# Conditioning stage reworked from two halves to four quarters: gathers, id registers, PSUM use, the h copy and split, and expert 0's first products

A Trainium2 kernel in raw Bass, reviewed for correctness before it was run.

## The reference

~~~python
import numpy as np
import jax
import jax.numpy as jnp
def _softmax(x, axis=-1):
    return jax.nn.softmax(x, axis=axis)
def _gelu(x):
    return jax.nn.gelu(x, approximate=True)
def _silu(x):
    return jax.nn.silu(x)
def _sigmoid(x):
    return jax.nn.sigmoid(x)
def _layernorm(x, axis=-1, eps=1e-05):
    m = jnp.mean(x, axis=axis, keepdims=True)
    v = jnp.var(x, axis=axis, keepdims=True)
    return (x - m) / jnp.sqrt(v + eps)
def _scatter_add(tgt, idx, src, axis=0):
    return tgt.at[idx].add(src)
def _segment_sum(src, seg, n):
    return jax.ops.segment_sum(src, seg, n)
kernel_name = 'mk_adaln_ffn_d1_seqx_r8_d677cd'
def setup_inputs(seed: int=0):
    np.random.seed(seed)
    _w = jnp.asarray
    def _rec_inputs():
        import jax
        import jax.numpy as jnp
        _rk = jax.random.key(seed)
        x = -0.0003929 + 0.9999 * jax.random.normal(jax.random.fold_in(_rk, 1), (32, 32, 128), jnp.float32)
        _lenS = 32 - jax.random.randint(jax.random.fold_in(_rk, 7), (32,), 0, max(1, 32 // 4) + 1, jnp.int32)
        _lenS2 = 32 - jax.random.randint(jax.random.fold_in(_rk, 8), (32,), 0, max(1, 32 // 4) + 1, jnp.int32)
        itok_B_0_63 = jax.random.randint(jax.random.fold_in(_rk, 11), (32,), 0, 64, jnp.int32)
        return (x, itok_B_0_63)
    x, itok_B_0_63 = _rec_inputs()
    def _L0_cond_setup():
        import jax, jax.numpy as jnp
        import numpy as np
        NUM_CATEGORIES = 64
        INPUT_DIM = 128
        HIDDEN_DIM = 128
        B = 32
        S = 64
        key = jax.random.key(seed)
        kx, kc, kw = jax.random.split(key, 3)
        x = jax.random.normal(kx, (B, S, INPUT_DIM), dtype=jnp.float32)
        cat_ids = jax.random.randint(kc, (B,), 0, NUM_CATEGORIES, dtype=jnp.int32)
        W = 0.02 * jax.random.normal(kw, (NUM_CATEGORIES, INPUT_DIM, HIDDEN_DIM), dtype=jnp.float32)
        b = jnp.zeros((NUM_CATEGORIES, HIDDEN_DIM), dtype=jnp.float32)
        return {'x': x, 'cat_ids': cat_ids, 'W': W, 'b': b}
    _L0_cond_all = _L0_cond_setup()
    _L0_cond_in = {k: v for k, v in _L0_cond_all.items() if k in ('W', 'b')}
    del _L0_cond_all
    def _L0_ffn_setup():
        import jax, jax.numpy as jnp
        import numpy as np
        SWIGLU_ALPHA = 1.702
        SWIGLU_LIMIT = 7.0
        TOP_K = 4
        key = jax.random.key(seed)
        k = jax.random.split(key, 5)
        B, S, D, E, I = (2, 128, 128, 8, 256)
        return {'hidden_states': jax.random.normal(k[0], (B, S, D), dtype=jnp.float32), 'router_weight': jax.random.normal(k[1], (E, D), dtype=jnp.float32) * 0.02, 'router_bias': jnp.zeros((E,), dtype=jnp.float32), 'gate_up_proj': jax.random.normal(k[2], (E, 2 * I, D), dtype=jnp.float32) * 0.02, 'gate_up_proj_bias': jnp.zeros((E, 2 * I), dtype=jnp.float32), 'down_proj': jax.random.normal(k[3], (E, D, I), dtype=jnp.float32) * 0.02, 'down_proj_bias': jnp.zeros((E, D), dtype=jnp.float32)}
    _L0_ffn_all = _L0_ffn_setup()
    _L0_ffn_in = {k: v for k, v in _L0_ffn_all.items() if k in ('router_weight', 'router_bias', 'gate_up_proj', 'gate_up_proj_bias', 'down_proj', 'down_proj_bias')}
    del _L0_ffn_all
    return {'x': x, 'itok_B_0_63': itok_B_0_63, 'L0_cond_W': _L0_cond_in['W'], 'L0_cond_b': _L0_cond_in['b'], 'L0_ffn_router_weight': _L0_ffn_in['router_weight'], 'L0_ffn_router_bias': _L0_ffn_in['router_bias'], 'L0_ffn_gate_up_proj': _L0_ffn_in['gate_up_proj'], 'L0_ffn_gate_up_proj_bias': _L0_ffn_in['gate_up_proj_bias'], 'L0_ffn_down_proj': _L0_ffn_in['down_proj'], 'L0_ffn_down_proj_bias': _L0_ffn_in['down_proj_bias']}
def reference(x, itok_B_0_63, L0_cond_W, L0_cond_b, L0_ffn_router_weight, L0_ffn_router_bias, L0_ffn_gate_up_proj, L0_ffn_gate_up_proj_bias, L0_ffn_down_proj, L0_ffn_down_proj_bias):
    import jax
    import jax.numpy as jnp
    def _L0_cond_ref(x, cat_ids, W, b):
        import jax, jax.numpy as jnp
        import numpy as np
        NUM_CATEGORIES = 64
        INPUT_DIM = 128
        HIDDEN_DIM = 128
        B = 32
        S = 64
        selected_W = W[cat_ids]
        selected_b = b[cat_ids]
        out = jnp.einsum('bsd,bdh->bsh', x, selected_W) + selected_b[:, None, :]
        return out
    def _L0_ffn_ref(hidden_states, router_weight, router_bias, gate_up_proj, gate_up_proj_bias, down_proj, down_proj_bias):
        import jax, jax.numpy as jnp
        import numpy as np
        SWIGLU_ALPHA = 1.702
        SWIGLU_LIMIT = 7.0
        TOP_K = 4
        B, S, D = hidden_states.shape
        E = router_weight.shape[0]
        x = hidden_states.reshape(-1, D)
        N = x.shape[0]
        logits = x @ router_weight.T + router_bias
        topk_logits, topk_idx = jax.lax.top_k(logits, TOP_K)
        topk_w = jax.nn.softmax(topk_logits.astype(jnp.float32), axis=-1)
        combine = jnp.zeros((N, E), dtype=jnp.float32)
        combine = combine.at[jnp.arange(N)[:, None], topk_idx].set(topk_w)
        gate_up = jnp.einsum('nd,ejd->nej', x, gate_up_proj) + gate_up_proj_bias
        gate, up = jnp.split(gate_up, 2, axis=-1)
        gate = jnp.minimum(gate, SWIGLU_LIMIT)
        up = jnp.clip(up, -SWIGLU_LIMIT, SWIGLU_LIMIT)
        act = (up + 1.0) * gate * jax.nn.sigmoid(SWIGLU_ALPHA * gate)
        out = jnp.einsum('nei,edi->ned', act, down_proj) + down_proj_bias
        y = jnp.einsum('ned,ne->nd', out, combine.astype(out.dtype))
        return y.reshape(B, S, D)
    x = x + _L0_ffn_ref(_L0_cond_ref(x, itok_B_0_63, L0_cond_W, L0_cond_b), L0_ffn_router_weight, L0_ffn_router_bias, L0_ffn_gate_up_proj, L0_ffn_gate_up_proj_bias, L0_ffn_down_proj, L0_ffn_down_proj_bias)
    return x
_drawn_inputs = setup_inputs
def setup_inputs(seed=0):
    import zlib
    import numpy as np
    out = dict(_drawn_inputs(seed))
    spreads = {'L0_cond_b': (0.0, 0.362),
     'L0_ffn_router_bias': (0.0, 0.1),
     'L0_ffn_gate_up_proj_bias': (0.0, 0.8),
     'L0_ffn_down_proj_bias': (0.0, 0.1)}
    factors = {'L0_ffn_gate_up_proj': 8.0, 'L0_ffn_down_proj': 6.111}
    for name, (base, spread) in spreads.items():
        noise = np.random.default_rng([zlib.crc32(name.encode()), seed]).standard_normal(out[name].shape)
        drawn = base * np.exp(spread * noise) if base else spread * noise
        out[name] = jnp.asarray(drawn.astype(out[name].dtype))
    for name, factor in factors.items():
        out[name] = (out[name] * factor).astype(out[name].dtype)
    return out
~~~

## The kernel before

This version passed the check below.

~~~python
import concourse.bass as bass
from concourse import mybir
from contextlib import ExitStack
F32 = mybir.dt.float32
F32R = mybir.dt.float32r
BF16 = mybir.dt.bfloat16
I32 = mybir.dt.int32
ALU = mybir.AluOpType
ACT = mybir.ActivationFunctionType
AX_X = mybir.AxisListType.X
P = 128
ALPHA = 1.702
LIMIT = 7.0
TOP_K = 4
WARM_UP = 10
FILL = [[0, 5, 3, 2], [1, 1, 1, 1]]
WHILE_SPLIT = 5
def adaln_moe_ffn_kernel(
    nc: bass.Bass,
    x_t: bass.AP,
    cat_ids: bass.AP,
    cond_w: bass.AP,
    params: bass.AP,
    gate_up_w: bass.AP,
    down_w: bass.AP,
    out_t: bass.AP,
):
    D, N = x_t.shape
    C = cond_w.shape[0]
    B = cat_ids.shape[1]
    S = N // B
    E = gate_up_w.shape[0]
    I2 = gate_up_w.shape[2]
    KT = I2 // 2 // P
    J = 2 * KT
    HALF = 512
    NH = N // HALF
    BH = HALF // S
    T = N // P
    TH = T // NH
    Q = NH * KT
    GH = BH // 4
    GROUPS = NH * GH
    SHARE = [{"sp": [2, 1, 1, 1], "act": [1, 2, 1, 1], "pool": [1, 1, 2, 2]},
             {"sp": [2, 2, 2, 2], "act": [0, 0, 0, 0], "pool": [2, 2, 2, 2]}]
    QUEUES = ("sp", "act", "pool")
    assert D == P and N == NH * HALF and NH == 2 and KT == 2 and E % 2 == 0 and E >= 6 and BH % 4 == 0
    def of(e, times, plus=0):
        if isinstance(e, int):
            return times * e + plus
        k, c = e
        return k * (2 * times) + (times * c + plus)
    def after(e, more):
        return e + more if isinstance(e, int) else (e[0], e[1] + more)
    with ExitStack() as ctx:
        def sb(name, shape, dt=F32):
            return ctx.enter_context(nc.sbuf_tensor(name, shape, dt))
        def pb(name, shape):
            return ctx.enter_context(nc.psum_tensor(name, shape, F32))
        def sem(name):
            return ctx.enter_context(nc.semaphore(name))
        y = sb("y", [P, N])
        w_sel = sb("w_sel", [P, B, D])
        cat_bc = sb("cat_bc", [C, B], I32)
        cat_f = sb("cat_f", [C, B])
        onehot = sb("onehot", [C, B])
        prm = sb("prm", [P, params.shape[1]])
        idle = sb("idle", [P, HALF], BF16)
        act_bias = sb("act_bias", [P, E, J])
        bias_now = sb("bias_now", [P, 2, J])
        h = sb("h", [P, N])
        h_hi = sb("h_hi", [P, N], F32R)
        h_lo = sb("h_lo", [P, N], F32R)
        gu_raw = sb("gu_raw", [P, 2, I2])
        gu_hi = [sb(f"gu_hi{i}", [P, I2], F32R) for i in range(2)]
        gu_lo = [sb(f"gu_lo{i}", [P, I2], F32R) for i in range(2)]
        dn = [sb(f"dn{i}", [P, KT * D]) for i in range(2)]
        gate = sb("gate", [P, 2, HALF])
        up = sb("up", [P, 2, HALF])
        z = sb("z", [P, 2, Q, HALF])
        scaled = sb("scaled", [P, NH, HALF])
        lg = sb("lg", [P, NH, TH, E])
        gap = sb("gap", [P, TH, E, E])
        before = sb("before", [P, TH, E, E])
        rank = sb("rank", [P, TH, E])
        top = sb("top", [P, TH])
        shifted = sb("shifted", [P, NH, TH, E])
        minus_one = sb("minus_one", [P, 1])
        table_probe = sb("table_probe", [P, 1])
        silu_s = sb("silu_s", [P, NH, TH, E])
        rest = sb("rest", [P, TH, E])
        inv_rest = sb("inv_rest", [P, TH, E])
        expd = sb("expd", [P, TH, E])
        kept = sb("kept", [P, TH, E])
        denom = sb("denom", [P, TH])
        rdenom = sb("rdenom", [P, TH])
        comb = sb("comb", [P, NH, TH, E])
        comb_t = sb("comb_t", [E, N])
        comb_bc = sb("comb_bc", [P, E, N])
        gate_ps = pb("gate_ps", [P, 2, HALF])
        up_ps = pb("up_ps", [P, 2, HALF])
        down_ps = pb("down_ps", [P, NH, HALF])
        misc_ps = pb("misc_ps", [P, 2, HALF])
        lg_ps = misc_ps[:, 0, 0:TH * E].rearrange("p (t e) -> p t e", e=E)
        cuts = [0]
        for width in (E, E * J, E, E, D, P, E * E, 1):
            cuts.append(cuts[-1] + width)
        router_w, gub, dnb, rb, cond_b, ident, least_gap, row_no = (
            prm[:, a:b] for a, b in zip(cuts, cuts[1:]))
        gub = gub.rearrange("p (e j) -> p e j", j=J)
        cond_b = cond_b[0:C, :]
        least_gap = least_gap.rearrange("p (e j) -> p e j", e=E)
        row_no = row_no[0:C, :]
        x_loaded = [sem(f"x_loaded{i}") for i in range(NH)]
        w_loaded = [sem(f"w_loaded{i}") for i in range(GROUPS)]
        w_loaded_pool = [sem(f"w_loaded_pool{i}") for i in range(GROUPS)]
        prm_loaded = sem("prm_loaded")
        cat_loaded = sem("cat_loaded")
        gu_loaded = [sem(f"gu_loaded{i}") for i in range(2)]
        dn_loaded = [sem(f"dn_loaded{i}") for i in range(2)]
        comb_loaded = [[sem(f"comb_loaded{half}_{i}") for i in range(2)] for half in range(NH)]
        out_stored = sem("out_stored")
        idle_ready = sem("idle_ready")
        minus_one_ready = sem("minus_one_ready")
        onehot_ready = sem("onehot_ready")
        biases_ready = sem("biases_ready")
        hps_ready = sem("hps_ready")
        hi_ready = sem("hi_ready")
        lo_ready = sem("lo_ready")
        logits_ready = sem("logits_ready")
        shifted_ready = sem("shifted_ready")
        silu_ready = sem("silu_ready")
        rank_ready = sem("rank_ready")
        comb_ready = sem("comb_ready")
        combt_ready = sem("combt_ready")
        combt_copied = sem("combt_copied")
        bias_placed = sem("bias_placed")
        w_hi_ready = sem("w_hi_ready")
        w_lo_ready = sem("w_lo_ready")
        gate_ready = sem("gate_ready")
        up_ready = sem("up_ready")
        gate_done = sem("gate_done")
        up_done = sem("up_done")
        up_clamped = sem("up_clamped")
        z_done = sem("z_done")
        down_step = sem("down_step")
        down_read = [sem(f"down_read{half}") for half in range(NH)]
        y_added = sem("y_added")
        dve_step = sem("dve_step")
        block = ctx.enter_context(nc.Block())
        def batches(half, queue, g):
            first = half * BH + sum(sum(SHARE[half][other]) for other in QUEUES[:QUEUES.index(queue)])
            counts = SHARE[half][queue]
            return range(first + sum(counts[:g]), first + sum(counts[:g + 1]))
        def load_ids(engine, regs, half, queue):
            first = batches(half, queue, 0)[0]
            count = sum(SHARE[half][queue])
            for i in range(0, count, 4):
                n = min(4, count - i)
                engine.load(regs[i:i + n], cat_ids[0:1, first + i:first + i + n])
        def gather(engine, regs, half, g, queue, loaded):
            first = batches(half, queue, 0)[0]
            for b in batches(half, queue, g):
                c = engine.snap(regs[b - first], min_val=0, max_val=C - 1)
                engine.dma_start(w_sel[:, b:b + 1, :],
                                 cond_w[bass.ds(c, 1), :, :].rearrange("c d k -> d c k")
                                 ).then_inc(loaded[half * GH + g], 16)
        @block.sync
        def _(sp):
            regs = [sp.alloc_register(f"sp_id{i}") for i in range(max(sum(share["sp"]) for share in SHARE))]
            def load_gate_up(e, slot):
                sp.dma_start(gu_raw[:, slot, :],
                             gate_up_w[bass.ds(of(e, 1), 1), :, :].rearrange("e d j -> d (e j)")
                             ).then_inc(gu_loaded[slot], 16)
            def load_down(e, slot):
                sp.dma_start(dn[slot][:, :], down_w[bass.ds(of(e, 1), 1), :, :].rearrange("e p n -> p (e n)")
                             ).then_inc(dn_loaded[slot], 16)
            def load_comb(e, half):
                sl = slice(half * HALF, (half + 1) * HALF)
                sp.dma_start(comb_bc[:, e, sl], comb_t[e:e + 1, sl].unsqueeze(1).to_broadcast([1, P, HALF])
                             ).then_inc(comb_loaded[half][e % 2], 16)
            sp.dma_start(prm[:, :], params).then_inc(prm_loaded, 16)
            for half in range(NH):
                load_ids(sp, regs, half, "sp")
                for g in range(GH):
                    gather(sp, regs, half, g, "sp", w_loaded)
                    if half == 0 and g == 0:
                        load_gate_up(0, 0)
            load_gate_up(1, 1)
            load_down(0, 0)
            load_down(1, 1)
            def reload_gate_up(e, slot):
                sp.wait_ge(w_lo_ready, of(e, 1, -1))
                load_gate_up(e, slot)
            def reload_down(e, slot):
                sp.wait_ge(down_step, of(e, Q, -Q))
                load_down(e, slot)
            reload_gate_up(2, 0)
            reload_gate_up(3, 1)
            for half in range(NH):
                sp.wait_ge(combt_copied, half + 1)
                load_comb(0, half)
                load_comb(1, half)
            for e in range(2, E):
                for half in range(NH):
                    sp.wait_ge(comb_loaded[half][e % 2], 16 * (e // 2))
                    load_comb(e, half)
            with sp.Fori(0, E // 2 - 2) as k:
                for slot in range(2):
                    reload_down((k, 2 + slot), slot)
                    reload_gate_up((k, 4 + slot), slot)
            for slot in range(2):
                reload_down(E - 2 + slot, slot)
            for half in range(NH):
                sp.wait_ge(y_added, NH * (E - 1) + half + 1)
                sp.dma_start(out_t[:, half * HALF:(half + 1) * HALF],
                             y[:, half * HALF:(half + 1) * HALF]).then_inc(out_stored, 16)
            sp.wait_ge(out_stored, 16 * NH)
        def split_hi(act, e, slot):
            act.wait_ge(gu_loaded[slot], of(e, 8, 16 - 8 * slot))
            nc.scalar.copy(gu_hi[slot][:, :], gu_raw[:, slot, :]).then_inc(w_hi_ready, 1)
            nc.scalar.copy(bias_now[:, slot, :], act_bias[:, bass.ds(of(e, 1), 1), :].rearrange("p e j -> p (e j)")
                           ).then_inc(bias_placed, 1)
        @block.scalar
        def _(act):
            regs = [act.alloc_register(f"act_id{i}") for i in range(sum(SHARE[0]["act"]))]
            act.dma_start(y[:, 0:HALF], x_t[:, 0:HALF]).then_inc(x_loaded[0], 16)
            load_ids(act, regs, 0, "act")
            for g in range(GH):
                gather(act, regs, 0, g, "act", w_loaded)
            act.wait_ge(minus_one_ready, 1)
            nc.scalar.activation(table_probe[:, :], minus_one[:, :], ACT.Silu)
            act.dma_start(y[:, HALF:N], x_t[:, HALF:N]).then_inc(x_loaded[1], 16)
            def copy_h(half):
                act.wait_ge(hps_ready, half + 1)
                nc.scalar.copy(h[:, half * HALF:(half + 1) * HALF], down_ps[:, half, :]).then_inc(down_read[half], 1)
            def router_silu(half):
                act.wait_ge(shifted_ready, half + 1)
                nc.scalar.activation(silu_s[:, half], shifted[:, half], ACT.Silu, bias=minus_one[:, 0:1]
                                     ).then_inc(silu_ready, 1)
            def copy_comb(half):
                act.wait_ge(combt_ready, half + 1)
                nc.scalar.copy(comb_t[:, half * HALF:(half + 1) * HALF], misc_ps[0:E, 1 - half, :]
                               ).then_inc(combt_copied, 1)
            def gate_of(e, slot, q):
                if q == 0:
                    act.wait_ge(bias_placed, of(e, 1, 1))
                act.wait_ge(gate_ready, of(e, Q, q + 1))
                if e != 0 or q >= 2:
                    act.wait_ge(z_done, of(e, Q, q - 1))
                nc.scalar.activation(gate[:, q % 2, :], gate_ps[:, q % 2, :], ACT.Silu,
                                     bias=bias_now[:, slot, q % KT:q % KT + 1], scale=ALPHA).then_inc(gate_done, 1)
            def up_of(e, slot, q):
                act.wait_ge(up_ready, of(e, Q, q + 1))
                nc.scalar.activation(up[:, q % 2, :], up_ps[:, q % 2, :], ACT.Identity,
                                     bias=bias_now[:, slot, KT + q % KT:KT + q % KT + 1], scale=1.0 / ALPHA).then_inc(up_done, 1)
            def pair(e, slot, q):
                gate_of(e, slot, q)
                up_of(e, slot, q)
            act.wait_ge(biases_ready, 2)
            split_hi(act, 0, 0)
            copy_h(0)
            pair(0, 0, 0)
            gate_of(0, 0, 1)
            router_silu(0)
            split_hi(act, 1, 1)
            copy_h(1)
            up_of(0, 0, 1)
            copy_comb(0)
            router_silu(1)
            pair(0, 0, 2)
            pair(0, 0, 3)
            copy_comb(1)
            def step(e, slot):
                for q in range(Q):
                    pair(e, slot, q)
                    if q == 1:
                        split_hi(act, after(e, 1), 1 - slot)
            with act.Fori(0, E // 2 - 1) as k:
                step((k, 1), 1)
                step((k, 2), 0)
            for q in range(Q):
                pair(E - 1, 1, q)
        @block.vector
        def _(dve):
            steps = [0]
            def link(ins):
                steps[0] += 1
                ins.then_inc(dve_step, 1)
                dve.wait_ge(dve_step, steps[0])
            def bc(ap):
                return ap.unsqueeze(2).to_broadcast([P, TH, E])
            nc.vector.memset(idle[:, :], 0.0).then_inc(idle_ready, 1)
            nc.vector.memset(minus_one[:, :], -1.0).then_inc(minus_one_ready, 1)
            dve.wait_ge(cat_loaded, 16)
            link(nc.vector.tensor_copy(cat_f[:, :], cat_bc[:, :]))
            dve.wait_ge(prm_loaded, 16)
            nc.vector.tensor_scalar(onehot[:, :], cat_f[:, :], row_no, None, ALU.is_equal).then_inc(onehot_ready, 1)
            nc.vector.tensor_scalar(act_bias[:, :, 0:KT], gub[:, :, 0:KT], ALPHA, None, ALU.mult).then_inc(biases_ready, 1)
            nc.vector.tensor_scalar(act_bias[:, :, KT:J], gub[:, :, KT:J], 1.0, 1.0 / ALPHA, ALU.add, ALU.mult).then_inc(biases_ready, 1)
            def split_lo(e, slot):
                dve.wait_ge(w_hi_ready, of(e, 1, 1))
                nc.vector.tensor_tensor(gu_lo[slot][:, :], gu_raw[:, slot, :], gu_hi[slot][:, :].bitcast(F32),
                                        ALU.subtract).then_inc(w_lo_ready, 1)
            def h_split(half):
                sl = slice(half * HALF, (half + 1) * HALF)
                dve.wait_ge(down_read[half], 1)
                nc.vector.tensor_copy(h_hi[:, sl], h[:, sl]).then_inc(hi_ready, 1)
                dve.wait_ge(hi_ready, half + 1)
                nc.vector.tensor_tensor(h_lo[:, sl], h[:, sl], h_hi[:, sl].bitcast(F32),
                                        ALU.subtract).then_inc(lo_ready, 1)
            def router(half):
                own_lg, s = lg[:, half], shifted[:, half]
                dve.wait_ge(logits_ready, half + 1)
                link(nc.vector.tensor_tensor(own_lg, lg_ps, rb.unsqueeze(1).to_broadcast([P, TH, E]), ALU.add))
                link(nc.vector.tensor_reduce(top[:, :], own_lg, AX_X, ALU.max))
                nc.vector.tensor_tensor(s, own_lg, bc(top[:, :]), ALU.subtract).then_inc(shifted_ready, 1)
                link(nc.vector.tensor_tensor(gap[:, :, :, :], own_lg.unsqueeze(2).to_broadcast([P, TH, E, E]),
                                             own_lg.unsqueeze(3).to_broadcast([P, TH, E, E]), ALU.subtract))
                link(nc.vector.tensor_tensor(before[:, :, :, :], gap[:, :, :, :],
                                             least_gap.unsqueeze(1).to_broadcast([P, TH, E, E]), ALU.is_ge))
                nc.vector.tensor_reduce(rank[:, :, :], before[:, :, :, :], AX_X, ALU.add).then_inc(rank_ready, 1)
                dve.wait_ge(silu_ready, half + 1)
                link(nc.vector.scalar_tensor_tensor(rest[:, :, :], s, -1.0, silu_s[:, half], ALU.add, ALU.subtract))
                link(nc.vector.reciprocal(inv_rest[:, :, :], rest[:, :, :]))
                link(nc.vector.tensor_tensor(expd[:, :, :], silu_s[:, half], inv_rest[:, :, :], ALU.mult))
                dve.wait_ge(rank_ready, half + 1)
                link(nc.vector.scalar_tensor_tensor(kept[:, :, :], rank[:, :, :], float(TOP_K), expd[:, :, :],
                                                    ALU.is_lt, ALU.mult))
                link(nc.vector.tensor_reduce(denom[:, :], kept[:, :, :], AX_X, ALU.add))
                link(nc.vector.reciprocal(rdenom[:, :], denom[:, :]))
                nc.vector.tensor_tensor(comb[:, half], kept[:, :, :], bc(rdenom[:, :]), ALU.mult
                                        ).then_inc(comb_ready, 1)
            def pair(e, slot, q):
                dve.wait_ge(up_done, of(e, Q, q + 1))
                nc.vector.tensor_scalar(up[:, q % 2, :], up[:, q % 2, :], (1.0 - LIMIT) / ALPHA,
                                        (1.0 + LIMIT) / ALPHA, ALU.max, ALU.min).then_inc(up_clamped, 1)
                dve.wait_ge(up_clamped, of(e, Q, q + 1))
                dve.wait_ge(gate_done, of(e, Q, q + 1))
                nc.vector.scalar_tensor_tensor(z[:, slot, q, :], gate[:, q % 2, :], SILU_AT_LIMIT,
                                               up[:, q % 2, :], ALU.min, ALU.mult).then_inc(z_done, 1)
            def add_expert(e, slot, half):
                sl = slice(half * HALF, (half + 1) * HALF)
                dve.wait_ge(comb_loaded[half][slot], of(e, 8, 16 - 8 * slot))
                dve.wait_ge(down_step, of(e, Q, KT * (half + 1)))
                nc.vector.scalar_tensor_tensor(
                    scaled[:, half, :], down_ps[:, half, :], dnb[:, bass.ds(of(e, 1), 1)],
                    comb_bc[:, bass.ds(of(e, 1), 1), sl].rearrange("p e n -> p (e n)"),
                    ALU.add, ALU.mult).then_inc(down_read[half], 1)
                dve.wait_ge(down_read[half], of(e, 1, 2))
                nc.vector.tensor_tensor(y[:, sl], y[:, sl], scaled[:, half, :], ALU.add).then_inc(y_added, 1)
            split_lo(0, 0)
            h_split(0)
            pair(0, 0, 0)
            router(0)
            split_lo(1, 1)
            h_split(1)
            pair(0, 0, 1)
            router(1)
            pair(0, 0, 2)
            pair(0, 0, 3)
            def step(e, slot, last=False):
                for q in range(Q):
                    pair(e, slot, q)
                    if q == 1 and not last:
                        split_lo(after(e, 1), 1 - slot)
                    if q >= Q - NH:
                        add_expert(after(e, -1), 1 - slot, q - (Q - NH))
            with dve.Fori(0, E // 2 - 1) as k:
                step((k, 1), 1)
                step((k, 2), 0)
            step(E - 1, 1, last=True)
            for half in range(NH):
                add_expert(E - 1, 1, half)
        @block.gpsimd
        def _(pool):
            regs = [pool.alloc_register(f"pool_id{i}") for i in range(max(sum(share["pool"]) for share in SHARE))]
            pool.dma_start(cat_bc[:, :], cat_ids.partition_broadcast(C)).then_inc(cat_loaded, 16)
            for half in range(NH):
                load_ids(pool, regs, half, "pool")
                for g in range(GH):
                    gather(pool, regs, half, g, "pool", w_loaded_pool)
        @block.tensor
        def _(pe):
            def stay_warm(ps, count):
                for _ in range(count):
                    nc.tensor.matmul(ps, idle[:, 0:P], idle[:, :], start=True, stop=True)
            def condition(half):
                hots = onehot[:, half * BH:(half + 1) * BH].unsqueeze(2).to_broadcast([C, BH, S])
                nc.tensor.matmul(down_ps[:, half, :], cond_b, hots, start=True, stop=False)
                pe.wait_ge(x_loaded[half], 16)
                for g in range(GH):
                    stay_warm(misc_ps[:, 1, :], FILL[half][g])
                    share = SHARE[half]
                    pe.wait_ge(w_loaded[half * GH + g], 16 * (share["sp"][g] + share["act"][g]))
                    pe.wait_ge(w_loaded_pool[half * GH + g], 16 * share["pool"][g])
                    for queue in QUEUES:
                        for b in batches(half, queue, g):
                            i = b - half * BH
                            last = nc.tensor.matmul(down_ps[:, half, i * S:(i + 1) * S], w_sel[:, b, :],
                                                    y[:, b * S:(b + 1) * S], start=False, stop=(i == BH - 1))
                last.then_inc(hps_ready, 1)
            def logits(half):
                pe.wait_ge(down_read[half], 1)
                if half > 0:
                    pe.wait_ge(shifted_ready, half)
                for t in range(TH):
                    at = half * HALF + t * P
                    last = nc.tensor.matmul(lg_ps[:, t, :], h[:, at:at + P], router_w, start=True, stop=True)
                last.then_inc(logits_ready, 1)
            def transpose_comb(half):
                pe.wait_ge(comb_ready, half + 1)
                for t in range(TH):
                    last = nc.tensor.transpose(misc_ps[0:E, 1 - half, t * P:(t + 1) * P], comb[:, half, t, :], ident)
                last.then_inc(combt_ready, 1)
            def product(ps, e, slot, tile, half):
                js = slice(tile * P, (tile + 1) * P)
                ns = slice(half * HALF, (half + 1) * HALF)
                nc.tensor.matmul(ps, gu_lo[slot][:, js], h_hi[:, ns], start=True, stop=False)
                nc.tensor.matmul(ps, gu_hi[slot][:, js], h_hi[:, ns], start=False, stop=False)
                if isinstance(e, int) and e == 0:
                    pe.wait_ge(lo_ready, half + 1)
                return nc.tensor.matmul(ps, gu_hi[slot][:, js], h_lo[:, ns], start=False, stop=True)
            def gate_of(e, slot, q):
                if e != 0 or q >= 2:
                    pe.wait_ge(gate_done, of(e, Q, q - 1))
                product(gate_ps[:, q % 2, :], e, slot, q % KT, q // KT).then_inc(gate_ready, 1)
            def up_of(e, slot, q):
                if e != 0 or q >= 2:
                    pe.wait_ge(up_done, of(e, Q, q - 1))
                product(up_ps[:, q % 2, :], e, slot, KT + q % KT, q // KT).then_inc(up_ready, 1)
            def down(e, slot, q):
                half, tile = q // KT, q % KT
                if tile == 0:
                    pe.wait_ge(down_read[half], of(e, 1, 1))
                pe.wait_ge(z_done, of(e, Q, q + 1))
                nc.tensor.matmul(down_ps[:, half, :], dn[slot][:, tile * D:(tile + 1) * D], z[:, slot, q, :],
                                 start=(tile == 0), stop=(tile == KT - 1)).then_inc(down_step, 1)
            def weights_ready(e):
                pe.wait_ge(w_lo_ready, of(e, 1, 1))
            pe.wait_ge(idle_ready, 1)
            stay_warm(misc_ps[:, 1, :], WARM_UP)
            pe.wait_ge(prm_loaded, 16)
            pe.wait_ge(onehot_ready, 1)
            condition(0)
            stay_warm(misc_ps[:, 1, :], WHILE_SPLIT)
            weights_ready(0)
            pe.wait_ge(hi_ready, 1)
            gate_of(0, 0, 0)
            up_of(0, 0, 0)
            logits(0)
            gate_of(0, 0, 1)
            condition(1)
            up_of(0, 0, 1)
            transpose_comb(0)
            logits(1)
            pe.wait_ge(hi_ready, 2)
            for q in range(2, Q):
                gate_of(0, 0, q)
                up_of(0, 0, q)
            def products(e, slot, q):
                if q == 0:
                    weights_ready(e)
                gate_of(e, slot, q)
                up_of(e, slot, q)
                if q == 0:
                    pe.wait_ge(dn_loaded[1 - slot], of(after(e, -1), 8, 16 - 8 * (1 - slot)))
                down(after(e, -1), 1 - slot, q)
            products(1, 1, 0)
            transpose_comb(1)
            with pe.Fori(0, E // 2 - 1) as k:
                for slot in (1, 0):
                    e = (k, 2 - slot)
                    for q in range(1, Q):
                        products(e, slot, q)
                    products(after(e, 1), 1 - slot, 0)
            for q in range(1, Q):
                products(E - 1, 1, q)
            pe.wait_ge(dn_loaded[1], 8 * (E - 2) + 16)
            for q in range(Q):
                down(E - 1, 1, q)
def _silu_at_limit():
    import math
    a = ALPHA * LIMIT
    return a / (1.0 + math.exp(-a))
SILU_AT_LIMIT = _silu_at_limit()
def kernel(x, itok_B_0_63, L0_cond_W, L0_cond_b, L0_ffn_router_weight, L0_ffn_router_bias,
           L0_ffn_gate_up_proj, L0_ffn_gate_up_proj_bias, L0_ffn_down_proj, L0_ffn_down_proj_bias):
    import numpy as np
    import concourse.bacc as bacc
    from concourse import mybir as mb
    from concourse.bass_utils import run_bass_kernel_spmd
    x = np.asarray(x)
    bsz, s, d = x.shape
    n = bsz * s
    gu = np.asarray(L0_ffn_gate_up_proj)
    dnw = np.asarray(L0_ffn_down_proj)
    e, i2, _ = gu.shape
    kt = i2 // 2 // P
    gub = np.asarray(L0_ffn_gate_up_proj_bias).reshape(e, 2 * kt, P).transpose(2, 0, 1).reshape(P, e * 2 * kt)
    cond_b = np.zeros((P, d), np.float32)
    cond_b[:L0_cond_b.shape[0]] = np.asarray(L0_cond_b)
    least_gap = np.where(np.tril(np.ones((e, e), bool), -1), 0.0, np.finfo(np.float32).tiny).astype(np.float32)
    arrays = {
        "x_t": x.reshape(n, d).T,
        "cat_ids": np.asarray(itok_B_0_63).reshape(1, bsz),
        "cond_w": np.asarray(L0_cond_W),
        "params": np.concatenate([
            np.asarray(L0_ffn_router_weight).T, gub, np.asarray(L0_ffn_down_proj_bias).T,
            np.broadcast_to(np.asarray(L0_ffn_router_bias).reshape(1, e), (P, e)), cond_b,
            np.eye(P, dtype=np.float32), np.broadcast_to(least_gap.reshape(1, e * e), (P, e * e)),
            np.arange(P, dtype=np.float32).reshape(P, 1)], axis=1),
        "gate_up_w": gu.transpose(0, 2, 1),
        "down_w": dnw.reshape(e, d, kt, P).transpose(0, 3, 2, 1).reshape(e, P, kt * d),
    }
    arrays = {k: np.ascontiguousarray(v) for k, v in arrays.items()}
    nc = bacc.Bacc("TRN2", target_bir_lowering=False, num_devices=1)
    args = [nc.dram_tensor(k, a.shape, mb.dt.from_np(a.dtype), kind="ExternalInput").ap() for k, a in arrays.items()]
    args.append(nc.dram_tensor("out_t", (d, n), mb.dt.float32, kind="ExternalOutput").ap())
    adaln_moe_ffn_kernel(nc, *args)
    got = run_bass_kernel_spmd(nc, [arrays], core_ids=[0]).results[0]["out_t"]
    return np.ascontiguousarray(np.asarray(got).T).reshape(bsz, s, d)
~~~

## The change

The start of the kernel is re-cut into four 256-column quarters, so that the h copy and its hi/lo split can begin once a quarter of the conditioning is done. The gathers of the per-category weights are shared out again over the SP, ACT and Pool queues. Each quarter has its own id registers, so ids load ahead of the gathers. Quarters alternate between the two `down_ps` banks, and a new `first_half` computes expert 0's gate and up products for the first 512 columns in two column pieces per bank. The `down_read` thresholds move up by one because each bank is now evacuated twice before the expert loop.

~~~diff
--- before.py
+++ after.py
@@ -11,11 +11,10 @@
 P = 128
 ALPHA = 1.702
 LIMIT = 7.0
 TOP_K = 4
-WARM_UP = 10
-FILL = [[0, 5, 3, 2], [1, 1, 1, 1]]
-WHILE_SPLIT = 5
+WARM_UP = 12
+FILL = [[0, 3], [1, 1], [0, 0], [0, 0]]
 def adaln_moe_ffn_kernel(
     nc: bass.Bass,
     x_t: bass.AP,
     cat_ids: bass.AP,
@@ -38,14 +37,16 @@
     BH = HALF // S
     T = N // P
     TH = T // NH
     Q = NH * KT
-    GH = BH // 4
-    GROUPS = NH * GH
-    SHARE = [{"sp": [2, 1, 1, 1], "act": [1, 2, 1, 1], "pool": [1, 1, 2, 2]},
-             {"sp": [2, 2, 2, 2], "act": [0, 0, 0, 0], "pool": [2, 2, 2, 2]}]
+    QUARTER = HALF // 2
+    QUARTERS = N // QUARTER
+    BQ = QUARTER // S
+    SHARE = [{"sp": 4, "act": 2, "pool": 2}, {"sp": 2, "act": 2, "pool": 4},
+             {"sp": 2, "act": 2, "pool": 4}, {"sp": 4, "act": 2, "pool": 2}]
     QUEUES = ("sp", "act", "pool")
-    assert D == P and N == NH * HALF and NH == 2 and KT == 2 and E % 2 == 0 and E >= 6 and BH % 4 == 0
+    GROUPS = 2
+    assert D == P and N == NH * HALF and NH == 2 and KT == 2 and E % 2 == 0 and E >= 6 and QUARTERS == len(SHARE)
     def of(e, times, plus=0):
         if isinstance(e, int):
             return times * e + plus
         k, c = e
@@ -111,10 +112,10 @@
         cond_b = cond_b[0:C, :]
         least_gap = least_gap.rearrange("p (e j) -> p e j", e=E)
         row_no = row_no[0:C, :]
         x_loaded = [sem(f"x_loaded{i}") for i in range(NH)]
-        w_loaded = [sem(f"w_loaded{i}") for i in range(GROUPS)]
-        w_loaded_pool = [sem(f"w_loaded_pool{i}") for i in range(GROUPS)]
+        w_loaded = [sem(f"w_loaded{i}") for i in range(QUARTERS * GROUPS)]
+        w_loaded_pool = [sem(f"w_loaded_pool{i}") for i in range(QUARTERS * GROUPS)]
         prm_loaded = sem("prm_loaded")
         cat_loaded = sem("cat_loaded")
         gu_loaded = [sem(f"gu_loaded{i}") for i in range(2)]
         dn_loaded = [sem(f"dn_loaded{i}") for i in range(2)]
@@ -147,28 +148,28 @@
         down_read = [sem(f"down_read{half}") for half in range(NH)]
         y_added = sem("y_added")
         dve_step = sem("dve_step")
         block = ctx.enter_context(nc.Block())
-        def batches(half, queue, g):
-            first = half * BH + sum(sum(SHARE[half][other]) for other in QUEUES[:QUEUES.index(queue)])
-            counts = SHARE[half][queue]
-            return range(first + sum(counts[:g]), first + sum(counts[:g + 1]))
-        def load_ids(engine, regs, half, queue):
-            first = batches(half, queue, 0)[0]
-            count = sum(SHARE[half][queue])
-            for i in range(0, count, 4):
-                n = min(4, count - i)
-                engine.load(regs[i:i + n], cat_ids[0:1, first + i:first + i + n])
-        def gather(engine, regs, half, g, queue, loaded):
-            first = batches(half, queue, 0)[0]
-            for b in batches(half, queue, g):
-                c = engine.snap(regs[b - first], min_val=0, max_val=C - 1)
-                engine.dma_start(w_sel[:, b:b + 1, :],
-                                 cond_w[bass.ds(c, 1), :, :].rearrange("c d k -> d c k")
-                                 ).then_inc(loaded[half * GH + g], 16)
+        def batches(t, queue, g):
+            first = t * BQ + sum(SHARE[t][other] for other in QUEUES[:QUEUES.index(queue)])
+            count = SHARE[t][queue] // GROUPS
+            return range(first + g * count, first + (g + 1) * count)
+        def id_registers(engine, queue):
+            return [[engine.alloc_register(f"{queue}_id{t}_{i}") for i in range(SHARE[t][queue])]
+                    for t in range(QUARTERS)]
+        def load_ids(engine, regs, t, queue):
+            first, count = batches(t, queue, 0)[0], SHARE[t][queue]
+            engine.load(regs[t], cat_ids[0:1, first:first + count])
+        def gather(engine, regs, t, queue, loaded):
+            for g in range(GROUPS):
+                for b in batches(t, queue, g):
+                    c = engine.snap(regs[t][b - batches(t, queue, 0)[0]], min_val=0, max_val=C - 1)
+                    engine.dma_start(w_sel[:, b:b + 1, :],
+                                     cond_w[bass.ds(c, 1), :, :].rearrange("c d k -> d c k")
+                                     ).then_inc(loaded[t * GROUPS + g], 16)
         @block.sync
         def _(sp):
-            regs = [sp.alloc_register(f"sp_id{i}") for i in range(max(sum(share["sp"]) for share in SHARE))]
+            regs = id_registers(sp, "sp")
             def load_gate_up(e, slot):
                 sp.dma_start(gu_raw[:, slot, :],
                              gate_up_w[bass.ds(of(e, 1), 1), :, :].rearrange("e d j -> d (e j)")
                              ).then_inc(gu_loaded[slot], 16)
@@ -179,14 +180,17 @@
                 sl = slice(half * HALF, (half + 1) * HALF)
                 sp.dma_start(comb_bc[:, e, sl], comb_t[e:e + 1, sl].unsqueeze(1).to_broadcast([1, P, HALF])
                              ).then_inc(comb_loaded[half][e % 2], 16)
             sp.dma_start(prm[:, :], params).then_inc(prm_loaded, 16)
-            for half in range(NH):
-                load_ids(sp, regs, half, "sp")
-                for g in range(GH):
-                    gather(sp, regs, half, g, "sp", w_loaded)
-                    if half == 0 and g == 0:
-                        load_gate_up(0, 0)
+            load_ids(sp, regs, 0, "sp")
+            load_ids(sp, regs, 1, "sp")
+            gather(sp, regs, 0, "sp", w_loaded)
+            load_gate_up(0, 0)
+            gather(sp, regs, 1, "sp", w_loaded)
+            load_ids(sp, regs, 2, "sp")
+            load_ids(sp, regs, 3, "sp")
+            gather(sp, regs, 2, "sp", w_loaded)
+            gather(sp, regs, 3, "sp", w_loaded)
             load_gate_up(1, 1)
             load_down(0, 0)
             load_down(1, 1)
             def reload_gate_up(e, slot):
@@ -222,19 +226,25 @@
             nc.scalar.copy(bias_now[:, slot, :], act_bias[:, bass.ds(of(e, 1), 1), :].rearrange("p e j -> p (e j)")
                            ).then_inc(bias_placed, 1)
         @block.scalar
         def _(act):
-            regs = [act.alloc_register(f"act_id{i}") for i in range(sum(SHARE[0]["act"]))]
+            regs = id_registers(act, "act")
             act.dma_start(y[:, 0:HALF], x_t[:, 0:HALF]).then_inc(x_loaded[0], 16)
             load_ids(act, regs, 0, "act")
-            for g in range(GH):
-                gather(act, regs, 0, g, "act", w_loaded)
+            load_ids(act, regs, 1, "act")
+            gather(act, regs, 0, "act", w_loaded)
+            gather(act, regs, 1, "act", w_loaded)
+            load_ids(act, regs, 2, "act")
+            load_ids(act, regs, 3, "act")
             act.wait_ge(minus_one_ready, 1)
             nc.scalar.activation(table_probe[:, :], minus_one[:, :], ACT.Silu)
             act.dma_start(y[:, HALF:N], x_t[:, HALF:N]).then_inc(x_loaded[1], 16)
-            def copy_h(half):
-                act.wait_ge(hps_ready, half + 1)
-                nc.scalar.copy(h[:, half * HALF:(half + 1) * HALF], down_ps[:, half, :]).then_inc(down_read[half], 1)
+            gather(act, regs, 2, "act", w_loaded)
+            gather(act, regs, 3, "act", w_loaded)
+            def copy_h(t):
+                act.wait_ge(hps_ready, t + 1)
+                nc.scalar.copy(h[:, t * QUARTER:(t + 1) * QUARTER], down_ps[:, t % 2, 0:QUARTER]
+                               ).then_inc(down_read[t % 2], 1)
             def router_silu(half):
                 act.wait_ge(shifted_ready, half + 1)
                 nc.scalar.activation(silu_s[:, half], shifted[:, half], ACT.Silu, bias=minus_one[:, 0:1]
                                      ).then_inc(silu_ready, 1)
@@ -259,14 +269,15 @@
                 up_of(e, slot, q)
             act.wait_ge(biases_ready, 2)
             split_hi(act, 0, 0)
             copy_h(0)
+            copy_h(1)
             pair(0, 0, 0)
-            gate_of(0, 0, 1)
+            pair(0, 0, 1)
             router_silu(0)
             split_hi(act, 1, 1)
-            copy_h(1)
-            up_of(0, 0, 1)
+            copy_h(2)
+            copy_h(3)
             copy_comb(0)
             router_silu(1)
             pair(0, 0, 2)
             pair(0, 0, 3)
@@ -301,13 +312,13 @@
             def split_lo(e, slot):
                 dve.wait_ge(w_hi_ready, of(e, 1, 1))
                 nc.vector.tensor_tensor(gu_lo[slot][:, :], gu_raw[:, slot, :], gu_hi[slot][:, :].bitcast(F32),
                                         ALU.subtract).then_inc(w_lo_ready, 1)
-            def h_split(half):
-                sl = slice(half * HALF, (half + 1) * HALF)
-                dve.wait_ge(down_read[half], 1)
+            def h_split(t):
+                sl = slice(t * QUARTER, (t + 1) * QUARTER)
+                dve.wait_ge(down_read[t % 2], t // 2 + 1)
                 nc.vector.tensor_copy(h_hi[:, sl], h[:, sl]).then_inc(hi_ready, 1)
-                dve.wait_ge(hi_ready, half + 1)
+                dve.wait_ge(hi_ready, t + 1)
                 nc.vector.tensor_tensor(h_lo[:, sl], h[:, sl], h_hi[:, sl].bitcast(F32),
                                         ALU.subtract).then_inc(lo_ready, 1)
             def router(half):
                 own_lg, s = lg[:, half], shifted[:, half]
@@ -346,17 +357,19 @@
                 nc.vector.scalar_tensor_tensor(
                     scaled[:, half, :], down_ps[:, half, :], dnb[:, bass.ds(of(e, 1), 1)],
                     comb_bc[:, bass.ds(of(e, 1), 1), sl].rearrange("p e n -> p (e n)"),
                     ALU.add, ALU.mult).then_inc(down_read[half], 1)
-                dve.wait_ge(down_read[half], of(e, 1, 2))
+                dve.wait_ge(down_read[half], of(e, 1, 3))
                 nc.vector.tensor_tensor(y[:, sl], y[:, sl], scaled[:, half, :], ALU.add).then_inc(y_added, 1)
             split_lo(0, 0)
             h_split(0)
+            h_split(1)
             pair(0, 0, 0)
             router(0)
+            pair(0, 0, 1)
             split_lo(1, 1)
-            h_split(1)
-            pair(0, 0, 1)
+            h_split(2)
+            h_split(3)
             router(1)
             pair(0, 0, 2)
             pair(0, 0, 3)
             def step(e, slot, last=False):
@@ -373,89 +386,100 @@
             for half in range(NH):
                 add_expert(E - 1, 1, half)
         @block.gpsimd
         def _(pool):
-            regs = [pool.alloc_register(f"pool_id{i}") for i in range(max(sum(share["pool"]) for share in SHARE))]
+            regs = id_registers(pool, "pool")
             pool.dma_start(cat_bc[:, :], cat_ids.partition_broadcast(C)).then_inc(cat_loaded, 16)
-            for half in range(NH):
-                load_ids(pool, regs, half, "pool")
-                for g in range(GH):
-                    gather(pool, regs, half, g, "pool", w_loaded_pool)
+            for t in range(QUARTERS):
+                load_ids(pool, regs, t, "pool")
+            for t in range(QUARTERS):
+                gather(pool, regs, t, "pool", w_loaded_pool)
         @block.tensor
         def _(pe):
-            def stay_warm(ps, count):
+            def stay_warm(count):
                 for _ in range(count):
-                    nc.tensor.matmul(ps, idle[:, 0:P], idle[:, :], start=True, stop=True)
-            def condition(half):
-                hots = onehot[:, half * BH:(half + 1) * BH].unsqueeze(2).to_broadcast([C, BH, S])
-                nc.tensor.matmul(down_ps[:, half, :], cond_b, hots, start=True, stop=False)
-                pe.wait_ge(x_loaded[half], 16)
-                for g in range(GH):
-                    stay_warm(misc_ps[:, 1, :], FILL[half][g])
-                    share = SHARE[half]
-                    pe.wait_ge(w_loaded[half * GH + g], 16 * (share["sp"][g] + share["act"][g]))
-                    pe.wait_ge(w_loaded_pool[half * GH + g], 16 * share["pool"][g])
+                    nc.tensor.matmul(misc_ps[:, 1, :], idle[:, 0:P], idle[:, :], start=True, stop=True)
+            def condition(t):
+                if t >= 2:
+                    pe.wait_ge(down_read[t % 2], t // 2)
+                hots = onehot[:, t * BQ:(t + 1) * BQ].unsqueeze(2).to_broadcast([C, BQ, S])
+                nc.tensor.matmul(down_ps[:, t % 2, 0:QUARTER], cond_b, hots, start=True, stop=False)
+                if t % 2 == 0:
+                    pe.wait_ge(x_loaded[t // 2], 16)
+                for g in range(GROUPS):
+                    stay_warm(FILL[t][g])
+                    pool_count = SHARE[t]["pool"] // GROUPS
+                    pe.wait_ge(w_loaded[t * GROUPS + g], 16 * (BQ // GROUPS - pool_count))
+                    pe.wait_ge(w_loaded_pool[t * GROUPS + g], 16 * pool_count)
                     for queue in QUEUES:
-                        for b in batches(half, queue, g):
-                            i = b - half * BH
-                            last = nc.tensor.matmul(down_ps[:, half, i * S:(i + 1) * S], w_sel[:, b, :],
-                                                    y[:, b * S:(b + 1) * S], start=False, stop=(i == BH - 1))
+                        for b in batches(t, queue, g):
+                            at = (b - t * BQ) * S
+                            last = nc.tensor.matmul(down_ps[:, t % 2, at:at + S], w_sel[:, b, :],
+                                                    y[:, b * S:(b + 1) * S], start=False, stop=(b == (t + 1) * BQ - 1))
                 last.then_inc(hps_ready, 1)
             def logits(half):
-                pe.wait_ge(down_read[half], 1)
                 if half > 0:
                     pe.wait_ge(shifted_ready, half)
                 for t in range(TH):
                     at = half * HALF + t * P
+                    if at % QUARTER == 0:
+                        pe.wait_ge(down_read[at // QUARTER % 2], half + 1)
                     last = nc.tensor.matmul(lg_ps[:, t, :], h[:, at:at + P], router_w, start=True, stop=True)
                 last.then_inc(logits_ready, 1)
             def transpose_comb(half):
                 pe.wait_ge(comb_ready, half + 1)
                 for t in range(TH):
                     last = nc.tensor.transpose(misc_ps[0:E, 1 - half, t * P:(t + 1) * P], comb[:, half, t, :], ident)
                 last.then_inc(combt_ready, 1)
-            def product(ps, e, slot, tile, half):
+            def product(ps, slot, tile, first, count, wait_lo=None):
                 js = slice(tile * P, (tile + 1) * P)
-                ns = slice(half * HALF, (half + 1) * HALF)
+                ns = slice(first, first + count)
                 nc.tensor.matmul(ps, gu_lo[slot][:, js], h_hi[:, ns], start=True, stop=False)
                 nc.tensor.matmul(ps, gu_hi[slot][:, js], h_hi[:, ns], start=False, stop=False)
-                if isinstance(e, int) and e == 0:
-                    pe.wait_ge(lo_ready, half + 1)
+                if wait_lo is not None:
+                    pe.wait_ge(lo_ready, wait_lo)
                 return nc.tensor.matmul(ps, gu_hi[slot][:, js], h_lo[:, ns], start=False, stop=True)
+            def first_half():
+                for t in range(2):
+                    pe.wait_ge(hi_ready, t + 1)
+                    cols = slice(t * QUARTER, (t + 1) * QUARTER)
+                    for q in range(KT):
+                        gate = product(gate_ps[:, q, cols], 0, q, t * QUARTER, QUARTER, t + 1)
+                        if t == 1:
+                            gate.then_inc(gate_ready, 1)
+                        up = product(up_ps[:, q, cols], 0, KT + q, t * QUARTER, QUARTER)
+                        if t == 1:
+                            up.then_inc(up_ready, 1)
             def gate_of(e, slot, q):
-                if e != 0 or q >= 2:
-                    pe.wait_ge(gate_done, of(e, Q, q - 1))
-                product(gate_ps[:, q % 2, :], e, slot, q % KT, q // KT).then_inc(gate_ready, 1)
+                pe.wait_ge(gate_done, of(e, Q, q - 1))
+                product(gate_ps[:, q % 2, :], slot, q % KT, q // KT * HALF, HALF).then_inc(gate_ready, 1)
             def up_of(e, slot, q):
-                if e != 0 or q >= 2:
-                    pe.wait_ge(up_done, of(e, Q, q - 1))
-                product(up_ps[:, q % 2, :], e, slot, KT + q % KT, q // KT).then_inc(up_ready, 1)
+                pe.wait_ge(up_done, of(e, Q, q - 1))
+                product(up_ps[:, q % 2, :], slot, KT + q % KT, q // KT * HALF, HALF).then_inc(up_ready, 1)
             def down(e, slot, q):
                 half, tile = q // KT, q % KT
                 if tile == 0:
-                    pe.wait_ge(down_read[half], of(e, 1, 1))
+                    pe.wait_ge(down_read[half], of(e, 1, 2))
                 pe.wait_ge(z_done, of(e, Q, q + 1))
                 nc.tensor.matmul(down_ps[:, half, :], dn[slot][:, tile * D:(tile + 1) * D], z[:, slot, q, :],
                                  start=(tile == 0), stop=(tile == KT - 1)).then_inc(down_step, 1)
             def weights_ready(e):
                 pe.wait_ge(w_lo_ready, of(e, 1, 1))
             pe.wait_ge(idle_ready, 1)
-            stay_warm(misc_ps[:, 1, :], WARM_UP)
+            stay_warm(WARM_UP)
             pe.wait_ge(prm_loaded, 16)
             pe.wait_ge(onehot_ready, 1)
             condition(0)
-            stay_warm(misc_ps[:, 1, :], WHILE_SPLIT)
+            condition(1)
             weights_ready(0)
-            pe.wait_ge(hi_ready, 1)
-            gate_of(0, 0, 0)
-            up_of(0, 0, 0)
+            first_half()
             logits(0)
-            gate_of(0, 0, 1)
-            condition(1)
-            up_of(0, 0, 1)
+            condition(2)
+            condition(3)
             transpose_comb(0)
             logits(1)
-            pe.wait_ge(hi_ready, 2)
+            pe.wait_ge(hi_ready, QUARTERS)
+            pe.wait_ge(lo_ready, QUARTERS)
             for q in range(2, Q):
                 gate_of(0, 0, q)
                 up_of(0, 0, q)
             def products(e, slot, q):
~~~

## The check

The check is the build for the chip, then a run in the instruction-level simulator with its race detector on. The run must end, and the outputs must be finite and agree with the reference within bounds. The ways it can end:

A. it passes
B. a data race: two accesses to the same memory (SBUF, PSUM or DRAM) that nothing orders, a PSUM bank conflict among them
C. a semaphore race: a wait that different increments can meet, or an increment or clear that is not ordered with a wait and can change what the wait sees
D. deadlock or hang: instructions wait on each other for ever, whether the build finds the cycle, the simulator stops, or the run times out
E. NaN or inf turns up in an output or on the way
F. wrong values: finite, but they differ from the reference by more than the check allows
G. a read of memory that was never written or still holds another tile's data, or an access out of bounds
H. the build refuses the kernel: no space, an operand or instruction that the hardware rules do not allow, or a check of the builder such as low-precision accumulation
I. the chip stops the program with an error

## The review, before the run

Sizes: N=1024, HALF=512, QUARTER=256, S=32, BQ=8, Q=4, E=8, C=64.

**`down_ps` and `down_read` (highest risk).** Quarter t uses bank `t % 2`, columns 0:256. `condition(2)` and `condition(3)` first run `pe.wait_ge(down_read[t % 2], t // 2)`, which is 1, so `copy_h(0)` and `copy_h(1)` have finished reading.
- Each `down_read` reaches 2 before expert work, and `add_expert(e)` makes it e+3, matching `of(e, 1, 3)`.
- `down(e)` needs `of(e, 1, 2)`: 2 for e=0 (both copies), and e+2 afterwards, which is the value after `add_expert(e-1)`. The tuple form in the loops gives the same numbers.
- `h_split(t)` waits 1, 1, 2, 2. `logits(1)` waits for 2 on both semaphores, at columns 512 and 768.
- ACT's increments precede DVE's through `down_step`. DVE's early waits precede the second ACT increments, because `first_half` needs `hi_ready` 1 and 2 before PE reaches `condition(2)`.

**Gathers.** t=0 covers sp 0–3, act 4–5, pool 6–7. t=1 covers 8–9, 10–11, 12–15. t=2 covers 16–17, 18–19, 20–23. t=3 covers 24–27, 28–29, 30–31. Every batch appears once.
- The `w_loaded` wait is 16·(4 − pool_count): 48, 32, 32, 48 per group, against sp+act counts 3, 2, 2, 3. Pool waits are 16, 32, 32, 16. All are full totals.
- The last batch in issue order is the last Pool one, b = 8t+7, so `stop` and `hps_ready` land on the final matmul.
- `x_loaded` is waited at t=0 and t=2, and PE order covers t=1 and t=3.

**Two column pieces in one bank.** The t=1 `start=True` in `first_half` clears the written bits of a gate or up bank whose columns 0:256 hold finished data. By the Trainium skill's PSUM page only bits are cleared, and the first group is already closed. `lg_ps` relied on the same property in the passing version. `gate_ready` and `up_ready` increment only at t=1, in order q=0 then q=1, so ACT reads complete banks. `gate_of(0,0,2)` waits for `gate_done` 1.

**h_hi and h_lo.** Each piece waits for `hi_ready` t+1, then `lo_ready` t+1 inside the gate product. The up product follows on the same engine. Before q=2 PE waits for 4 on both.

**misc_ps.** Filler writes bank 1 only for t=0 and 1, before any transpose. `logits(1)` rewrites bank 0 after `shifted_ready` 1. `transpose_comb(1)` waits for `comb_ready` 2.

**Deadlock trace.**
- PE: conditions 0, 1, `first_half`, `logits(0)`, conditions 2, 3, `transpose_comb(0)`, `logits(1)`.
- ACT: copies 0, 1, pairs 0, 1, `router_silu(0)`, `split_hi(1)`, copies 2, 3, `copy_comb(0)`, `router_silu(1)`.
- DVE: splits 0, 1, pair 0, `router(0)`, pair 1, `split_lo(1)`, splits 2, 3, `router(1)`.
- ACT's first two pairs need no `z_done`. `router(0)` needs only `logits(0)` and a silu that ACT reaches without DVE's pair 1. `copy_comb(0)` follows copy 3, as `transpose_comb(0)` follows `condition(3)`. SP's wait for `w_lo_ready` 2 needs gate_up 1, issued earlier. No cycle.

**Reused SBUF.** `gate` and `up` slots are rewritten from q=2 after `z_done` 1 and 2, and `z_done` still rises in q order. `bias_now` slot 1 is fresh at `split_hi(1,1)`. `y` is updated only after `down_step`, which follows every conditioning read.

**Uninitialised reads.** `down_ps` columns 256:512 are unread until `down` writes the whole bank.

**Build.** Shapes agree (256 = 8·32). Semaphore, SBUF and PSUM totals are unchanged. Id loads stay at four or fewer, and unaligned id offsets existed before. No call to the old `stay_warm`, `product` or `batches` remains.

**Numerics.** The same products and splits on the same values.

**Least trust:** `id_registers`. SP and Pool now hold 12 id registers each instead of 8, and ACT 8 instead of 5, beside the snapped copies. The growth is modest and no register is overwritten while a snapped value may use it.

Chances: A 89%, B 3%, C 1.5%, D 2%, E 0.5%, F 1%, G 0.5%, H 2%, I 0.5%.

Forecast: A

## The result

The version passed the check.

## Which parts matter

Each of these was run through the same check:

- the change without its part at lines 305 to 358 (from `def h_split(half):`) of the kernel before: read memory that it had not written, or went out of bounds ("RuntimeError: Attempt to read data for sbuf tensor h (id: 15) accessed memory that's partially uninitialized")

## Why

The riskiest place is the double use of each `down_ps` bank before the expert loop, with `down_read` as its count. ACT increments each `down_read` twice, through `copy_h(0)` and `copy_h(2)` for bank 0 and `copy_h(1)` and `copy_h(3)` for bank 1. `add_expert(e)` then takes it from e+2 to e+3.

- `dve.wait_ge(down_read[half], of(e, 1, 3))` waits for the increment of the instruction just issued, the write of `scaled`. With the old `of(e, 1, 2)` the wait would already be met, and nothing would order the read of `scaled` after its write (not run on its own).
- `pe.wait_ge(down_read[half], of(e, 1, 2))` in `down` asks for e+2, the value after `add_expert(e-1)`. With the old plus of 1, expert 1's `down` would be let through by the two copies, and its `start=True` matmul could overwrite the bank before `add_expert(0)` read it (not run).

The second place is `h`, and here a run decides. `copy_h(t)` writes 256 columns. The new `h_split(t)` reads the same 256 and waits with `dve.wait_ge(down_read[t % 2], t // 2 + 1)`, which gives 1, 1, 2, 2. With lines 305 to 358 left as before, `h_split(0)` still read `h[:, 0:512]` once `down_read[0]` reached 1. At that count only columns 0:256 are sure to be written, and `copy_h(1)` comes later in ACT's order. That run stopped on `h` as "partially uninitialized", which fits this reading. The left-out range also holds the `add_expert` threshold and the new DVE order. The run stopped at `h`, so it says nothing separate about them.

`logits` uses the same pairing. It calls `pe.wait_ge(down_read[at // QUARTER % 2], half + 1)` at columns 0, 256, 512 and 768, so it waits for each quarter's own copy.

The reuse of a bank by `condition(2)` and `condition(3)` is ordered more than once. Their own `pe.wait_ge(down_read[t % 2], t // 2)` asks for 1. Earlier in PE's order, `first_half` has waited for `hi_ready` 1 and 2, which DVE raises after its own waits for the first two copies, and `logits(0)` has waited for 1 on both semaphores. In this order the conditions' own waits are therefore redundant, though they would matter if the conditions were moved ahead of both.

In `first_half` each gate or up bank is filled in two column pieces, each with its own `start=True`. The Trainium skill's PSUM page says that such a start clears written bits over the bank, not data, and the first piece's group is already closed. Within `first_half`, `gate_ready` and `up_ready` rise only under `if t == 1:`. Raising them at t=0 as well would let ACT read a bank whose upper columns are unwritten (not run).

The `h_lo` reads are covered by `wait_lo` in the gate product of each piece, with the up product behind it on the same engine. Later products rely on `pe.wait_ge(lo_ready, QUARTERS)`.

Gather counts stay full totals. `w_loaded` is waited for at 48, 32, 32 and 48 per group, against three, two, two and three SP and ACT DMAs. Pool waits are 16, 32, 32 and 16.

On order between engines, PE's `transpose_comb(0)` now follows `condition(3)`, and ACT's `copy_comb(0)` follows `copy_h(3)`. Had ACT run `copy_comb(0)` between `split_hi(act, 1, 1)` and `copy_h(2)`, it would wait on a transpose that PE reaches only after `logits(0)`, the two conditions and `comb_ready`, none of which needs `copy_h(2)`. That could cost time but would not close a cycle (not run).

The evidence does not settle whether each remaining threshold is needed on its own, nor whether the kernel is faster.

## On a chip

The simulator pass leaves open whether the written bits behave on silicon when the second column piece issues its `start=True`; the Trainium skill's PSUM page reports measurements on trn2 that only bits are cleared, which supports the code. Whether the new queue shares and filler counts save time on a chip rests on nothing shown.

## The review in hindsight

The forecast was right. The deciding step was the count of `down_read`: two copies per bank, then "`add_expert(e)` makes it e+3, matching `of(e, 1, 3)`", with `down` checked at e+2 and `h_split` at "1, 1, 2, 2". The run with the DVE part left out failed on `h`, the buffer that this count protects.

One small gap remains. Under uninitialised reads the review closed only the upper columns of `down_ps` and did not list `h`. It checked the thresholds of `h_split` but not that its columns match those of `copy_h`, which the shared `QUARTER` slices show. Its argument for `condition(2)` and `condition(3)` from their own waits was right; the earlier waits in `first_half` and `logits(0)` give the same order.

Its least-trusted place, the larger set of id registers, did not trouble the build.

## What to carry to other kernels

When a stage is cut into smaller pieces, check that each reader's columns and its wait shrink together with the writer's, or that its wait covers all the pieces it reads. A threshold that used to mean a whole half may now mean only a quarter, and the run with the old reader stopped on partly unwritten `h`, which fits that kind of mismatch. When a semaphore gains increments early in a kernel, recount every later wait on it, those in loops included. When a bank is filled by several `start=True` groups in turn, check that their columns are disjoint, that each group is closed before the next one starts, and that the ready signal comes after the last piece.
